# Two graph layers: label-weighted neighbour aggregation, then graph attention, with residuals

A Trainium2 kernel in raw Bass, and a series of changes to it. Each change is traced through the code, then its result is given.

The kernel handles 5000 rows as ten groups of 500, each group held as four overlapping tiles of 128 rows. In the first phase the tensor engine builds adjacency blocks and label products, the scalar engine turns the former into `mask`, the vector engine forms `gbuf`, and matmuls accumulate into `acc_a` while the previous group is normalised and projected. In the second phase each turn takes one group: positive and negative edge masks for 20 pairs of blocks are written into four-slot buffers by the scalar and vector engines and consumed by matmuls into `acc_b`. The scalar engine evacuates the sums, the vector engine adds them and forms the reciprocals by which the scalar engine scales them, and the sync engine stores the rows. Counted semaphores order all five instruction streams, with most counts derived from the group or turn number.

## The inputs

The reference program's inputs, by name, type and shape:

~~~text
x: float32 [5000, 128]
adj: float32 [5000, 5000]
L0_gnn_h0: float32 [5000, 128]
L0_gnn_y: float32 [5000, 16]
L1_gnn_cmt_weight: float32 [4096, 1]
L1_gnn_W: float32 [128, 128]
L1_gnn_a1: float32 [128, 1]
L1_gnn_a2: float32 [128, 1]
~~~

## The kernel

This version passes the check below. Parts that the changes do not touch are left out, as marked.

~~~python
from contextlib import ExitStack
import concourse.bass as bass
from concourse import mybir
ALU = mybir.AluOpType
ACT = mybir.ActivationFunctionType
F32 = mybir.dt.float32
F16 = mybir.dt.float16
BF16 = mybir.dt.bfloat16
U8 = mybir.dt.uint8
AX = mybir.AxisListType
RMAX = bass.bass_isa.ReduceOp.max
P = 128
N = 5000
F = 128
C = 16
GROUPS = 10
GR = N // GROUPS
T = 4
ST = (GR - P) // (T - 1)
DUP = P - ST
NT = GROUPS * T
GW = T * P
HALF = GROUPS // 2
SLOTS = 5
EPS = 1e-5
L1_EPS = 1e-12
H_SCALE = 1024.0
B_SCALE = 16384.0
SLOPE = 0.2
MIX = 0.9
PAIRS = NT // 2
FIRST = 2 * T
EARLY = NT - T
EARLY_PAIRS = 2
TAIL = (range(0, T - 1), range(T - 1, T))
NEG_ACT = (5, 9, 14)
F1 = F + 1
TW = 2 * F1 + 1
HT_STEPS, WH_STEPS = (26, 28), (30, 32)
def graph_layers(nc, x, adj, h0, y, w, a1, a2, out, spill, f1_dram):
    with ExitStack() as ctx:
        def sb(name, shape, dt=F32):
            return ctx.enter_context(nc.sbuf_tensor(name, shape, dt))
        def sem(name):
            return ctx.enter_context(nc.semaphore(name))
# ... lines 46 to 60 left out
        def at(lo, n, dt=F32):
            v = arena[:, lo:lo + n]
            return v if dt == F32 else v.bitcast(dt)
# ... lines 64 to 94 left out
        ps = ctx.enter_context(nc.psum_tensor("ps", [P, 8, 512], F32))
# ... lines 96 to 106 left out
        stats_set, var_set, std_set = sem("stats_set"), sem("var_set"), sem("std_set")
        za_set, za_split, h_set = sem("za_set"), sem("za_split"), sem("h_set")
        h0_in, h0_added = sem("h0_in"), sem("h0_added")
        adj_in = [sem(f"adj_in{i}") for i in range(SLOTS)]
        blk_t, blk_y = sem("blk_t"), sem("blk_y")
        mask_set, g_set = sem("mask_set"), sem("g_set")
        group_done, staged_a, summed_a = sem("group_done"), sem("staged_a"), sem("summed_a")
        x1_set, spilled = sem("x1_set"), sem("spilled")
        var1_set, std1_set, zb_set = sem("var1_set"), sem("std1_set"), sem("zb_set")
        ht_raw, ht_set, wh_raw, wh_out = sem("ht_raw"), sem("ht_set"), sem("wh_raw"), sem("wh_out")
        hs_set, f1t_raw, f1t_set, f1_out, f1_in = (
            sem("hs_set"), sem("f1t_raw"), sem("f1t_set"), sem("f1_out"), sem("f1_in"))
        hsb_set, mean_raw, mw_set = sem("hsb_set"), sem("mean_raw"), sem("mw_set")
# ... lines 120 to 130 left out
        dve_turn, f12_set = sem("dve_turn"), sem("f12_set")
        def rows(src, row0, width, col0=0, ncols=None):
            v = src[bass.ds(row0, GR), :] if not isinstance(row0, int) else src[row0:row0 + GR, :]
            return bass.AP(tensor=v.tensor, offset=v.offset + col0,
                           ap=[[width, P], [ST * width, T], [1, ncols or width]])
        def of_turn(q):
            return (q + HALF) % GROUPS
        def dsn(i, n):
            return slice(i, i + n) if isinstance(i, int) else bass.ds(i, n)
        def one(v, i):
            return v[:, dsn(i, 1)].rearrange("p k c -> p (k c)")
        block = ctx.enter_context(nc.Block())
        @block.sync
        def _(sp):
            def load_f1(q):
                flat = f1_dram[of_turn(q) * T:(of_turn(q) + 1) * T, :]
                sp.dma_start(f1b[:, q % HALF * GW:(q % HALF + 1) * GW],
                             bass.AP(tensor=flat.tensor, offset=flat.offset, ap=[[0, P], [1, GW]])
                             ).then_inc(f1_in, 16)
            for g in range(GROUPS):
                sp.dma_start(xs[:, g * T:(g + 1) * T, :], rows(x, g * GR, F)).then_inc(x_in[g], 16)
            for g in range(GROUPS):
                if g:
                    sp.wait_ge(h0_added, g)
                else:
                    sp.wait_ge(h_set, GROUPS)
                sp.dma_start(h0buf, rows(h0, g * GR, F)).then_inc(h0_in, 16)
                if g < HALF:
                    sp.wait_ge(mask_set, (g + 1) * NT)
                    sp.dma_start(spill[g], mask[:, g].rearrange("p k c -> p (k c)")
                                 ).then_inc(spilled, 16)
                    sp.wait_ge(spilled, (g + 1) * 16)
            sp.wait_ge(f1t_set, 1)
            sp.dma_start(f1_dram[0:EARLY, :], f1t[0][0:EARLY, :]).then_inc(f1_out, 16)
            sp.wait_ge(f1_out, 16)
            for q in range(HALF - 1):
                if q:
                    sp.wait_ge(f1_in, q * 16)
                load_f1(q)
            sp.wait_ge(f1t_set, 2)
            sp.dma_start(f1_dram[EARLY:NT, :], f1t[1][0:NT - EARLY, :]).then_inc(f1_out, 16)
            sp.wait_ge(f1_out, 32)
            sp.wait_ge(f1_in, (HALF - 1) * 16)
            load_f1(HALF - 1)
            for q in range(GROUPS):
                if q < HALF:
                    sp.wait_ge(v_set, (q + 1) * PAIRS)
                    sp.dma_start(mask[:, q].rearrange("p k c -> p (k c)"), spill[q]).then_inc(reloaded, 16)
                    sp.wait_ge(f1_in, (q + HALF) * 16)
                    load_f1(q + HALF)
                    sp.wait_ge(reloaded, (q + 1) * 16)
                if q == HALF - 1:
                    done = range(HALF)
                elif q >= HALF:
                    done = (q,)
                else:
                    done = ()
                for d in done:
                    sp.wait_ge(out_ready, d + (len(TAIL) if d == GROUPS - 1 else 1))
                    g = (d + HALF) % GROUPS
                    o = out[g * GR:(g + 1) * GR, :]
                    sp.dma_start(bass.AP(tensor=o.tensor, offset=o.offset,
                                         ap=[[F, ST], [ST * F, T], [1, F]]),
                                 xs[0:ST, g * T:(g + 1) * T, :]).then_inc(out_done, 16)
                    sp.dma_start(out[g * GR + T * ST:(g + 1) * GR, :], xs[ST:P, g * T + T - 1, :]
                                 ).then_inc(out_done, 16)
            sp.wait_ge(out_done, 16 * 2 * GROUPS)
        @block.gpsimd
        def _(pool):
            nc.gpsimd.memset(ident[:], 0.0).then_inc(pool_step, 1)
            nc.gpsimd.memset(identb[:], 0.0).then_inc(pool_step, 1)
            nc.gpsimd.memset(const[:, 0:1], EPS).then_inc(const_set, 1)
            nc.gpsimd.memset(const[:, 1:2], -2.0).then_inc(const_set, 1)
            pool.wait_ge(pool_step, 2)
            for i, done in ((ident, ident_set), (identb, identb_set)):
                nc.gpsimd.affine_select(out=i[:], in_=i[:], compare_op=ALU.not_equal, fill=1.0,
                                        base=0, pattern=[[-1, P]], channel_multiplier=1).then_inc(done, 1)
            nc.gpsimd.memset(const[:, 3:4], 1.0).then_inc(const_set, 1)
            pool.wait_ge(x_in[4], 16)
            def load(g, i):
                pool.dma_start(abuf[:, i % SLOTS], rows(adj, g * GR, N, i * GR, GR)
                               ).then_inc(adj_in[i % SLOTS], 16)
            def add_parts(p):
                pool.wait_ge(staged_a, p * 2 + 2)
                nc.gpsimd.tensor_tensor(sums_a[:, :, 0:F], sums_a[:, :, 0:F], sums_a[:, :, F1:F + F1],
                                        ALU.add).then_inc(summed_a, 1)
            def low_h(c):
                pool.wait_ge(za_split, 2 * c + 2)
                hg = hm[:, c * T:(c + 1) * T]
                nc.gpsimd.tensor_tensor(hg[:, :, F1:F + F1], za[:, c % 2], hg[:, :, 0:F], ALU.subtract
                                        ).then_inc(h_set, 1)
            for i in range(SLOTS):
                load(0, i)
            low_h(0)
            for i in range(GROUPS):
                if i + 1 < GROUPS:
                    low_h(i + 1)
                pool.wait_ge(blk_t, (i + 1) * T)
                load(0 if i + SLOTS < GROUPS else 1, (i + SLOTS) % GROUPS)
            add_parts(0)
            with pool.Fori(1, GROUPS - 1) as g:
                for i in range(GROUPS):
                    pool.wait_ge(blk_t, g * NT + (i + 1) * T)
                    load(g if i + SLOTS < GROUPS else g + 1, (i + SLOTS) % GROUPS)
                add_parts(g)
            for i in range(SLOTS):
                pool.wait_ge(blk_t, (GROUPS - 1) * NT + (i + 1) * T)
                load(GROUPS - 1, i + SLOTS)
            add_parts(GROUPS - 1)
            for i in range(2):
                pool.wait_ge(pm_set, i + 1)
                nc.gpsimd.partition_all_reduce(gm[:, i:i + 1], pm[:, i:i + 1], P, RMAX).then_inc(gm_set, 1)
            pool.wait_ge(bw_set, 1)
            for c in range(GROUPS):
                if c:
                    pool.wait_ge(xm_set, c)
                nc.gpsimd.tensor_tensor(
                    zs[:, :, 1, :], wh[:, c * T:(c + 1) * T, 0:F1],
                    dwc[:, c * T:(c + 1) * T].unsqueeze(2).to_broadcast([P, T, F1]), ALU.mult
                    ).then_inc(zx_set, 1)
        @block.tensor
        def _(pe):
# ... lines 253 to 276 left out
            def labels(g, k):
                nc.tensor.matmul(bY[k % 2], yt[0:C, k * P:(k + 1) * P], yt[0:C, dsn(g * GW, GW)],
                                 start=True, stop=True).then_inc(blk_y, 1)
            def add(g, k, first):
                if first and k % T == 0:
                    pe.wait_ge(h_set, k // T + 1)
                pe.wait_ge(g_set, g * NT + (k + 1))
                for t in range(T):
                    if k == 0 and not first and t % 2 == 0:
                        pe.wait_ge(staged_a, g * 2 + (t // 2 - 1))
                    last = nc.tensor.matmul(acc_a[:, t, :], gbuf[:, k % 4, t * P:(t + 1) * P],
                                            hm[:, k, 0:F + F1], start=(k == 0), stop=(k == NT - 1))
                    if k == NT - 1 and t % 2:
                        last.then_inc(group_done, 1)
            def transpose_h(p, part, bank=bP):
                pe.wait_ge(zb_set, p + 1)
                for t in (2 * part, 2 * part + 1):
                    last = nc.tensor.transpose(bank[:, t * P:(t + 1) * P], zb[:, t, :], ident[:])
                last.then_inc(ht_raw, 1)
            def project(p, part, bank=bP):
                pe.wait_ge(ht_set, p * 2 + (part + 1))
                for i in range(2):
                    t = 2 * part + i
                    last = nc.tensor.matmul(bank[:, i * (F + 2):(i + 1) * (F + 2)], hT[:, t * P:(t + 1) * P],
                                            wx[:], start=True, stop=True)
                last.then_inc(wh_raw, 1)
            def group_a(g, first=False, final=False):
                for k in range(NT):
                    ahead = (g if k + 2 < NT else g + 1, (k + 2) % NT)
                    going = not (final and k + 2 >= NT)
                    if not first:
                        if k - 1 in HT_STEPS:
                            pe.wait_ge(ht_set, g * 2 + (HT_STEPS.index(k - 1) - 1))
                        if k - 1 in WH_STEPS:
                            pe.wait_ge(wh_out, g * 2 + (WH_STEPS.index(k - 1) - 1))
                    if going:
                        fill(*ahead)
                    if not first and k in (*HT_STEPS, *WH_STEPS):
                        pe.wait_ge(mask_set, g * NT + (k + 2))
                        if k in HT_STEPS:
                            transpose_h(g - 1, HT_STEPS.index(k))
                        else:
                            project(g - 1, WH_STEPS.index(k))
                    if k == 0 and not first:
                        pe.wait_ge(g_set, g * NT + (k + 1))
                        labels(*ahead)
                    add(g, k, first)
                    if going and (k or first):
                        labels(*ahead)
# ... lines 326 to 339 left out
            pe.wait_ge(f1t_set, 1)
            for part in range(2):
                project(GROUPS - 1, part, bY[part])
            pe.wait_ge(f12_set, 2)
            nc.tensor.transpose(ps[0:NT - EARLY, 0, 0:P], f1c[:, EARLY:NT], ident[:]).then_inc(f1t_raw, 1)
            pe.wait_ge(f1t_set, 2)
            pe.wait_ge(staged_a, GROUPS * 2)
            def mean_wh():
                pe.wait_ge(hsb_set, 1)
                nc.tensor.matmul(ps[:, 2, 0:F], hsb, wx[:, 0:F], start=True, stop=True).then_inc(mean_raw, 1)
                pe.wait_ge(mw_set, 1)
            mean_wh()
            def turn(q, first=False):
                for p in range(PAIRS):
                    if first and p % 2 == 0:
                        pe.wait_ge(xm_set, p // 2 + 1)
                    pe.wait_ge(mp_set, q * PAIRS + (p + 1))
                    pe.wait_ge(mn_set, q * PAIRS + (p + 1))
                    for t in range(T):
                        if p == 0 and not first:
                            pe.wait_ge(evac, q * T + (t + 1 - T))
                        for j in range(2):
                            k = 2 * p + j
                            for m, src in enumerate((mpos, mneg)):
                                last = nc.tensor.matmul(
                                    acc_b[:, t, m, :], src[:, p % 4, j, t * P:(t + 1) * P],
                                    xm[:, k, m].rearrange("p h c -> p (h c)"),
                                    start=(k == 0), stop=(k == NT - 1))
                        if p == PAIRS - 1:
                            last.then_inc(tile_done, 1)
                    if p < PAIRS - 1:
                        last.then_inc(m_used, 1)
                    else:
                        pe.wait_ge(tile_done, q * T + T)
                        pe.sem_inc(m_used, 1)
# ... lines 375 to 378 left out
        def _(act):
# ... lines 380 to 386 left out
            def deviation_0(i, lo, hi):
                act.wait_ge(var_set, i + 1)
                nc.scalar.activation(inv[:, lo:hi], mv[:, lo:hi, 1], ACT.Sqrt, bias=const[:, 0:1]
                                     ).then_inc(std_set, 1)
            act.wait_ge(const_set, 3)
            deviation_0(0, 0, FIRST)
            for g in range(GROUPS):
                act.wait_ge(yt_raw, g + 1)
                nc.scalar.copy(yt[0:C, g * GW:(g + 1) * GW], ps[0:C, g % 2, :]).then_inc(yt_set, 1)
            act.wait_ge(wT_raw, 1)
            nc.scalar.copy(wT, ps[:, 4, 0:F]).then_inc(wT_set, 1)
            act.wait_ge(wa_raw, 1)
            nc.scalar.copy(wx[:, F:F + 2], ps[:, 5, 0:2]).then_inc(wx_set, 1)
            nc.scalar.copy(wx[:, 0:F], wraw).then_inc(wx_set, 1)
            def high_h(c):
                act.wait_ge(za_set, c + 1)
                nc.scalar.activation(hm[:, c * T:(c + 1) * T, 0:F], za[:, c % 2], ACT.Relu, scale=H_SCALE
                                     ).then_inc(za_split, 1)
            def full_h(c):
                nc.scalar.activation(za[:, c % 2], za[:, c % 2], ACT.Relu, scale=H_SCALE
                                     ).then_inc(za_split, 1)
            def stage_a(p):
                for b in range(2):
                    act.wait_ge(group_done, p * 2 + (b + 1))
                    nc.scalar.copy(sums_a[:, 2 * b:2 * b + 2, :], acc_a[:, 2 * b:2 * b + 2, :]
                                   ).then_inc(staged_a, 1)
            def deviation(p):
                act.wait_ge(var1_set, p + 1)
                nc.scalar.activation(inv[:, dsn(p * T, T)], mv[:, dsn(p * T, T), 1], ACT.Sqrt,
                                     bias=const[:, 0:1]).then_inc(std1_set, 1)
            def relu_h(p, part, bank=bP):
                act.wait_ge(ht_raw, p * 2 + (part + 1))
                c = slice(2 * part * P, 2 * (part + 1) * P)
                nc.scalar.activation(hT[:, c], bank[:, c], ACT.Relu).then_inc(ht_set, 1)
            def collect(p, part, bank=bP):
                act.wait_ge(wh_raw, p * 2 + (part + 1))
                nc.scalar.copy(wh[:, dsn(p * T + 2 * part, 2), :],
                               bank[:, 0:2 * (F + 2)].rearrange("p (t c) -> p t c", t=2)
                               ).then_inc(wh_out, 1)
            def group_a(g, first=False, over=False):
                for k in range(NT):
                    if k == 0 and over:
                        act.wait_ge(spilled, g * 16 - 16 * (HALF - 1))
                    act.wait_ge(blk_t, g * NT + (k + 1))
                    nc.scalar.activation(mask[:, dsn(g % HALF, 1), k, :].rearrange("p s c -> p (s c)"),
                                         bT[k % 2], ACT.Copy, scale=2.0).then_inc(mask_set, 1)
                    if first and k % T < 2 and k // T + 1 < GROUPS:
                        (high_h, full_h)[k % T](k // T + 1)
                    if not first:
                        if k == 1:
                            stage_a(g - 1)
                        if k == 17:
                            deviation(g - 1)
                        if k - 2 in HT_STEPS:
                            relu_h(g - 1, HT_STEPS.index(k - 2))
                        if k - 2 in WH_STEPS:
                            collect(g - 1, WH_STEPS.index(k - 2))
            high_h(0)
            full_h(0)
            deviation_0(1, FIRST, NT)
            group_a(0, first=True)
            with act.Fori(1, HALF) as g:
                group_a(g)
            with act.Fori(HALF, GROUPS) as g:
                group_a(g, over=True)
            stage_a(GROUPS - 1)
            act.wait_ge(f1t_raw, 1)
            nc.scalar.copy(f1t[0][0:EARLY, :], ps[0:EARLY, 2, 0:P]).then_inc(f1t_set, 1)
            deviation(GROUPS - 1)
            nc.scalar.activation(const[:, 2:3], const[:, 0:1], ACT.Exp)
            for part, bank in enumerate((bP, ps[:, 0, :])):
                relu_h(GROUPS - 1, part, bank)
            for part in range(2):
                collect(GROUPS - 1, part, bY[part])
            def hi_features(c):
                if c:
                    act.wait_ge(xm_set, c)
                for t in range(T):
                    k = c * T + t
                    last = nc.scalar.activation(zs[:, t, 0, :], wh[:, k, 0:F1], ACT.Copy,
                                                scale=bwc[:, k:k + 1])
                last.then_inc(zx_set, 1)
                act.wait_ge(zx_set, 2 * c + 2)
                nc.scalar.copy(xm[:, c * T:(c + 1) * T, :, 0, :], zs).then_inc(zx_hi, 1)
            def positive(q, p, first):
                act.wait_ge(v_set, q * PAIRS + (p + 1))
                if p >= 4 or not first:
                    act.wait_ge(m_used, q * PAIRS + (p - 3))
                if p in NEG_ACT and not first:
                    done = 2 * (NEG_ACT.index(p) - len(NEG_ACT))
                    per = 2 * len(NEG_ACT)
                    nc.scalar.activation(mneg[:, p % 4], vbuf[:, p % 4], ACT.Abs, bias=const[:, 1:2]
                                         ).then_inc(neg_step, 1)
                    act.wait_ge(neg_step, q * per + (done + 1))
                    nc.scalar.activation(mneg[:, p % 4], mneg[:, p % 4], ACT.Relu, bias=const[:, 3:4],
                                         scale=-1.0).then_inc(neg_step, 1)
                    act.wait_ge(neg_step, q * per + (done + 2))
                nc.scalar.activation(mpos[:, p % 4], vbuf[:, p % 4], ACT.Relu, bias=const[:, 1:2]
                                     ).then_inc(mp_set, 1)
            def evacuate(q):
                act.wait_ge(stage_free, q + 1)
                g4 = of_turn(q) * T
                for t in range(T):
                    act.wait_ge(tile_done, q * T + (t + 1))
                    for m, factor in enumerate((ac, cc)):
                        last = nc.scalar.activation(raw[m][:, t].rearrange("p h c -> p (h c)"),
                                                    acc_b[:, t, m, :], ACT.Copy,
                                                    scale=factor[:, dsn(g4 + t, 1)])
                    last.then_inc(evac, 1)
            def edgeless(q, part=0, tiles=range(T)):
                act.wait_ge(none_set, q + 1 + part)
                for t in tiles:
                    last = nc.scalar.activation(raw[1][:, t, 0, 0:F], mw, ACT.Copy,
                                                scale=den[:, 0, t:t + 1])
                last.then_inc(mean_in, 1)
            def divide(q, part=0, tiles=range(T)):
                act.wait_ge(rec_b, q + 1 + part)
                for t in tiles:
                    last = nc.scalar.activation(num[:, t, 0:F], num[:, t, 0:F], ACT.Relu, scale=rec[:, t:t + 1])
                last.then_inc(relu_set, 1)
            def turn(q, first=False):
                for p in range(PAIRS):
                    if p >= EARLY_PAIRS or not first:
                        positive(q, p, first)
                    if not first:
                        if p == 0:
                            act.wait_ge(ac_set, 2)
                            evacuate(q - 1)
                        if p == 10:
                            act.wait_ge(mw_set, 1)
                            edgeless(q - 1)
                        if p == 13:
                            divide(q - 1)
                    if first and p % 2 == 0 and p // 2 + 1 < GROUPS:
                        hi_features(p // 2 + 1)
                    if first and p == 1:
                        act.wait_ge(row_set, 2)
                        nc.scalar.activation(ac, ac, ACT.Exp).then_inc(ac_set, 1)
                        nc.scalar.activation(cc, cc, ACT.Exp).then_inc(ac_set, 1)
            positive(0, 0, True)
            act.wait_ge(sm_set, 2)
            nc.scalar.activation(bcol, f2c, ACT.Exp, bias=sm[:, 0:1]).then_inc(bd_set, 1)
            nc.scalar.activation(dcol, f2c, ACT.Exp, bias=sm[:, 1:2], scale=SLOPE).then_inc(bd_set, 1)
            act.wait_ge(f1t_raw, 2)
            nc.scalar.copy(f1t[1][0:NT - EARLY, :], ps[0:NT - EARLY, 0, 0:P]).then_inc(f1t_set, 1)
            for p in range(1, EARLY_PAIRS):
                positive(0, p, True)
            act.wait_ge(bw_set, 1)
            hi_features(0)
            turn(0, first=True)
            with act.Fori(1, GROUPS) as q:
                turn(q)
            evacuate(GROUPS - 1)
            for i, tiles in enumerate(TAIL):
                edgeless(GROUPS - 1, i, tiles)
                divide(GROUPS - 1, i, tiles)
        @block.vector
        def _(dve):
            step = [0]
            def chain(ins):
                step[0] += 1
                ins.then_inc(dve_step, 1)
                dve.wait_ge(dve_step, step[0])
            chain(nc.vector.memset(hm[:, :, F:F1], 1.0))
            nc.vector.memset(hm[0:DUP].rearrange("p (g t) c -> p g t c", t=T)[:, :, 1:T, F], 0.0)
            def statistics(g):
                if g < GROUPS:
                    dve.wait_ge(x_in[g], 16)
                    for k in range(g * T, g * T + T):
                        last = nc.vector.bn_stats(stats[:, k, :], xs[:, k, :])
                    last.then_inc(stats_set, 1)
            def aggregate(g):
                dve.wait_ge(stats_set, g + 1)
                for k in range(g * T, g * T + T):
                    last = nc.vector.bn_aggr(mv[:, k, :], stats[:, k, :])
                if g in (FIRST // T - 1, GROUPS - 1):
                    last.then_inc(var_set, 1)
            def newton(lo, n):
                i, t, v = inv[:, lo:lo + n], tmp[:, 0:n], mv[:, lo:lo + n, 1]
                chain(nc.vector.reciprocal(t, i))
                chain(nc.vector.scalar_tensor_tensor(t, v, EPS, t, ALU.add, ALU.mult))
                chain(nc.vector.tensor_tensor(t, t, i, ALU.add))
                chain(nc.vector.tensor_scalar(t, t, 0.5, None, ALU.mult))
                chain(nc.vector.reciprocal(i, t))
                chain(nc.vector.memset(i[0:DUP].rearrange("p (g t) -> p g t", t=T)[:, :, 1:T], 0.0))
            def normalise(dst, g, tiles=range(T)):
                for t in tiles:
                    k = g * T + t
                    last = nc.vector.tensor_scalar(dst[:, t, :], one(xs, k), mv[:, dsn(k, 1), 0],
                                                   inv[:, dsn(k, 1)], ALU.subtract, ALU.mult)
                return last
            def rows_0(c, tiles=range(T)):
                if c >= 2 and 0 in tiles:
                    dve.wait_ge(h_set, c - 1)
                last = normalise(za[:, c % 2], c, tiles)
                if T - 1 in tiles:
                    last.then_inc(za_set, 1)
            def recip(p):
                dve.wait_ge(staged_a, p * 2 + 2)
                nc.vector.tensor_scalar(rec[:], sums_a[:, :, F], L1_EPS, H_SCALE / MIX, ALU.max, ALU.mult
                                        ).then_inc(prep, 1)
            def recip2(p):
                dve.wait_ge(prep, p * PREP + 1)
                nc.vector.reciprocal(rec[:], rec[:]).then_inc(prep, 1)
            def add_h0(p):
                dve.wait_ge(h0_in, p * 16 + 16)
                xg = xs[:, dsn(p * T, T), :].rearrange("p t c -> p (t c)")
                nc.vector.scalar_tensor_tensor(xg, h0buf.rearrange("p t c -> p (t c)"), 1.0 - MIX, xg,
                                               ALU.mult, ALU.add).then_inc(h0_added, 1)
            def update(p, t):
                if t == 0:
                    dve.wait_ge(h0_added, p + 1)
                    dve.wait_ge(prep, p * PREP + 2)
                    dve.wait_ge(summed_a, p + 1)
                xk = one(xs, p * T + t)
                nc.vector.scalar_tensor_tensor(xk, sums_a[:, t, 0:F], rec[:, t:t + 1], xk,
                                               ALU.mult, ALU.add).then_inc(x1_set, 1)
            def moments(p, t):
                dve.wait_ge(x1_set, p * T + (t + 1))
                dve.sem_inc(dve_turn, 1)
                nc.vector.bn_stats(stats1[:, t, :], one(xs, p * T + t)).then_inc(prep, 1)
            def gather(p):
                dve.wait_ge(prep, p * PREP + 6)
                dve.sem_inc(dve_turn, 1)
                for t in range(T):
                    last = nc.vector.bn_aggr(mv1[:, t, :], stats1[:, t, :])
                last.then_inc(prep, 1)
            def keep(p):
                dve.wait_ge(prep, p * PREP + 7)
                nc.vector.tensor_copy(mv[:, dsn(p * T, T), :], mv1[:, :, :]).then_inc(var1_set, 1)
            def newton_step(p, i):
                if i == 0:
                    dve.wait_ge(std1_set, p + 1)
                else:
                    dve.wait_ge(prep, p * PREP + (7 + i))
                dve.sem_inc(dve_turn, 1)
                for n, make in enumerate(NEWTON):
                    if n == i:
                        make(inv[:, dsn(p * T, T)], tmp[:, 0:T], mv[:, dsn(p * T, T), 1]).then_inc(prep, 1)
            NEWTON = (
                lambda i, t, v: nc.vector.reciprocal(t, i),
                lambda i, t, v: nc.vector.scalar_tensor_tensor(t, v, EPS, t, ALU.add, ALU.mult),
                lambda i, t, v: nc.vector.tensor_tensor(t, t, i, ALU.add),
                lambda i, t, v: nc.vector.tensor_scalar(t, t, 0.5, None, ALU.mult),
                lambda i, t, v: nc.vector.reciprocal(i, t),
            )
            PREP = 12
            def rows_h(p, half):
                if half == 0:
                    dve.wait_ge(prep, p * PREP + PREP)
                last = normalise(zb, p, (2 * half, 2 * half + 1))
                if half:
                    last.then_inc(zb_set, 1)
            def sum_h(p, part):
                dve.wait_ge(ht_set, p * 2 + (part + 1))
                hv = hT.rearrange("p (t c) -> p t c", t=T)
                last = nc.vector.tensor_reduce(hsum[:, dsn(p * 3 + part, 1)],
                                               hv[:, 2 * part:2 * part + 2, DUP:P], AX.XY, ALU.add)
                if part:
                    last = nc.vector.tensor_reduce(hsum[:, dsn(p * 3 + 2, 1)], hv[:, 0, 0:DUP], AX.X,
                                                   ALU.add)
                last.then_inc(hs_set, 1)
            def largest(p, part):
                dve.wait_ge(wh_out, p * 2 + (part + 1))
                nc.vector.tensor_reduce(top[:, dsn(p * 2 + part, 1)], wh[:, dsn(p * T + 2 * part, 2), 0:F],
                                        AX.XY, ALU.max, apply_absolute_value=True).then_inc(top_set, 1)
            PARTS = {
                2: lambda p: add_h0(p), 3: lambda p: recip(p), 4: lambda p: recip2(p),
                5: lambda p: update(p, 0), 6: lambda p: update(p, 1),
                7: lambda p: update(p, 2), 8: lambda p: update(p, 3),
                9: lambda p: moments(p, 0), 10: lambda p: moments(p, 1),
                11: lambda p: moments(p, 2), 12: lambda p: moments(p, 3),
                13: lambda p: gather(p), 15: lambda p: keep(p),
                19: lambda p: newton_step(p, 0), 20: lambda p: newton_step(p, 1),
                21: lambda p: newton_step(p, 2), 22: lambda p: newton_step(p, 3),
                23: lambda p: newton_step(p, 4), 24: lambda p: rows_h(p, 0), 25: lambda p: rows_h(p, 1),
                HT_STEPS[0] + 3: lambda p: sum_h(p, 0), HT_STEPS[1] + 3: lambda p: sum_h(p, 1),
                WH_STEPS[0] + 3: lambda p: largest(p, 0), WH_STEPS[1] + 3: lambda p: largest(p, 1),
            }
            def group_a(g, first=False):
                for k in range(NT):
                    dve.wait_ge(mask_set, g * NT + (k + 1))
                    dve.wait_ge(blk_y, g * NT + (k + 1))
                    m = mask[:, dsn(g % HALF, 1), k, :].rearrange("p s c -> p (s c)")
                    nc.vector.scalar_tensor_tensor(gbuf[:, k % 4, :], m, 0.5, bY[k % 2],
                                                   ALU.mult, ALU.mult).then_inc(g_set, 1)
                    if first and k // T + 2 < GROUPS:
                        rows_0(k // T + 2, (k % T,))
                    if not first and k in PARTS:
                        PARTS[k](g - 1)
# ... lines 677 to 706 left out
            def negative(q, p, first):
                dve.wait_ge(v_set, q * PAIRS + (p + 1))
                if p in NEG_ACT and not first:
                    dve.wait_ge(mn_set, q * PAIRS + p)
                    dve.sem_inc(mn_set, 1)
                    return
                if p >= 4 or not first:
                    dve.wait_ge(m_used, q * PAIRS + (p - 3))
                nc.vector.tensor_scalar(mneg[:, p % 4], vbuf[:, p % 4], 2.0, None, ALU.is_equal
                                        ).then_inc(mn_set, 1)
            def columns(lo, hi):
                nc.vector.tensor_copy(f12.rearrange("p (c k) -> p c k", c=2)[:, :, lo:hi],
                                      wh[:, lo:hi, F:F + 2].rearrange("p k c -> p c k")
                                      ).then_inc(f12_set, 1)
                chain(nc.vector.tensor_scalar(nf2[:, lo:hi], wh[:, lo:hi, F + 1], -1.0, None, ALU.mult))
# ... lines 722 to 756 left out
            chain(nc.vector.tensor_scalar(hs1, hs1, 1.0 / N, None, ALU.mult))
            nc.vector.tensor_scalar(hsb, ident[:], 0.0, hs1, ALU.mult, ALU.add).then_inc(hsb_set, 1)
            dve.wait_ge(mean_raw, 1)
            nc.vector.tensor_scalar(mw, ps[:, 2, 0:F], sm[:, 3:4], None, ALU.mult).then_inc(mw_set, 1)
            def low_features(c):
                dve.wait_ge(zx_hi, c + 1)
                xg = xm[:, c * T:(c + 1) * T]
                nc.vector.tensor_tensor(xg[:, :, :, 1, :], zs, xg[:, :, :, 0, :], ALU.subtract
                                        ).then_inc(xm_set, 1)
            FIN = 5
            def add_sums(q):
                dve.wait_ge(evac, q * T + T)
                nc.vector.tensor_tensor(raw[0], raw[0], raw[1], ALU.add).then_inc(fin, 1)
            def add_low(q):
                dve.wait_ge(fin, q * FIN + 1)
                nc.vector.tensor_tensor(num, num, raw[0][:, :, 1, :], ALU.add).then_inc(fin, 1)
            def edgeless(q):
                dve.wait_ge(fin, q * FIN + 2)
                nc.vector.tensor_scalar(den[:, 0, :], num[:, :, F], 0.0, None, ALU.is_equal
                                        ).then_inc(none_set, 1)
            def whole(q):
                dve.wait_ge(none_set, q + 1)
                nc.vector.tensor_tensor(den[:, 1, :], num[:, :, F], den[:, 0, :], ALU.add
                                        ).then_inc(fin, 1)
            def invert(q):
                dve.wait_ge(fin, q * FIN + 3)
                nc.vector.reciprocal(den[:, 1, :], den[:, 1, :]).then_inc(fin, 1)
            def scale_rec(q):
                dve.wait_ge(fin, q * FIN + 4)
                nc.vector.tensor_scalar(rec[:], den[:, 1, :], sm[:, 2:3], None, ALU.mult).then_inc(fin, 1)
            def add_mean(q):
                dve.wait_ge(mean_in, q + 1)
                dve.wait_ge(fin, q * FIN + 5)
                nc.vector.tensor_tensor(num[:, :, 0:F], num[:, :, 0:F], raw[1][:, :, 0, 0:F], ALU.add
                                        ).then_inc(rec_b, 1)
            def result(q):
                dve.wait_ge(relu_set, q + 1)
                xg = xs[:, dsn(of_turn(q) * T, T), :]
                nc.vector.tensor_tensor(xg, xg, num[:, :, 0:F], ALU.add).then_inc(out_ready, 1)
            def free_stage(q):
                dve.wait_ge(out_ready, q + 1)
                dve.sem_inc(stage_free, 1)
            RESULT = {
                4: lambda q: add_sums(q), 7: lambda q: add_low(q), 8: lambda q: edgeless(q),
                9: lambda q: whole(q), 10: lambda q: invert(q), 11: lambda q: scale_rec(q),
                12: lambda q: add_mean(q), 16: lambda q: result(q), 18: lambda q: free_stage(q),
            }
            def turn(q, first=False, back=False):
                for p in range(PAIRS + 1):
                    if p == 0 and back:
                        dve.wait_ge(reloaded, q * 16 - 16 * (HALF - 1))
                    if p == 0 and not first:
                        dve.wait_ge(f1_in, q * 16 + 16)
                    early = first and p < EARLY_PAIRS
                    if p < PAIRS and not early:
                        compare(q, p, first)
                    if first and p % 2 == 0 and p < PAIRS:
                        low_features(p // 2)
                    if not first and p in RESULT:
                        RESULT[p](q - 1)
                    if p > 0 and not (first and p - 1 < EARLY_PAIRS):
                        negative(q, p - 1, first)
            turn(0, first=True)
            dve.wait_ge(xm_set, GROUPS)
            dve.sem_inc(stage_free, 1)
            with dve.Fori(1, HALF) as q:
                turn(q)
            with dve.Fori(HALF, GROUPS) as q:
                turn(q, back=True)
            for i, tiles in enumerate(TAIL):
                ts = slice(tiles[0], tiles[-1] + 1)
                dve.wait_ge(evac, (GROUPS - 1) * T + ts.stop)
                chain(nc.vector.tensor_tensor(raw[0][:, ts], raw[0][:, ts], raw[1][:, ts], ALU.add))
                chain(nc.vector.tensor_tensor(num[:, ts], num[:, ts], raw[0][:, ts, 1, :], ALU.add))
                nc.vector.tensor_scalar(den[:, 0, ts], num[:, ts, F], 0.0, None, ALU.is_equal
                                        ).then_inc(none_set, 1)
                dve.wait_ge(none_set, GROUPS + i)
                chain(nc.vector.tensor_tensor(den[:, 1, ts], num[:, ts, F], den[:, 0, ts], ALU.add))
                chain(nc.vector.reciprocal(den[:, 1, ts], den[:, 1, ts]))
                chain(nc.vector.tensor_scalar(rec[:, ts], den[:, 1, ts], sm[:, 2:3], None, ALU.mult))
                dve.wait_ge(mean_in, GROUPS + i)
                nc.vector.tensor_tensor(num[:, ts, 0:F], num[:, ts, 0:F], raw[1][:, ts, 0, 0:F], ALU.add
                                        ).then_inc(rec_b, 1)
            for i, tiles in enumerate(TAIL):
                ts = slice(tiles[0], tiles[-1] + 1)
                k = of_turn(GROUPS - 1) * T
                dve.wait_ge(relu_set, GROUPS + i)
                xg = xs[:, k + ts.start:k + ts.stop, :]
                nc.vector.tensor_tensor(xg, xg, num[:, ts, 0:F], ALU.add).then_inc(out_ready, 1)
_INS = ["x", "adj", "L0_gnn_h0", "L0_gnn_y", "L1_gnn_W", "L1_gnn_a1", "L1_gnn_a2"]
def kernel(**inputs):
    import numpy as _np
    import concourse.bacc as _bacc
    from concourse.bass_utils import run_bass_kernel_spmd as _run
    nc = _bacc.Bacc("TRN2", target_bir_lowering=False, num_devices=1)
    arrays, args = {}, []
    for name in _INS:
        a = _np.ascontiguousarray(inputs[name])
        arrays[f"in_{name}_dram"] = a
        args.append(nc.dram_tensor(f"in_{name}_dram", a.shape, mybir.dt.from_np(a.dtype),
                                   kind="ExternalInput").ap())
    out = nc.dram_tensor("out_0_dram", (N, F), F32, kind="ExternalOutput").ap()
    spill = nc.dram_tensor("mask_spill", (HALF, P, NT * GW), U8, kind="Internal").ap()
    f1_dram = nc.dram_tensor("f1_row", (NT, P), F32, kind="Internal").ap()
    graph_layers(nc, *args, out, spill, f1_dram)
    r = _run(nc, [arrays], core_ids=[0])
    return r.results[0]["out_0_dram"]
~~~

## The check

Each version is built for the chip and then run in the instruction-level simulator with its race detector on. The run must end, and the outputs must be finite and agree with the reference within bounds. A version can fail by a data race (a PSUM bank conflict among them), a semaphore race, a deadlock, NaN or inf, wrong values, a read of memory that it has not written, or a refusal by the build. The simulator fills memory that was never written with NaN and refuses most reads of bytes that still belong to an earlier tile.

## Change 1, to the kernel above

This one passes the check and is taken as given; some later changes start from it.

~~~diff
--- before.py
+++ after.py
@@ -32,8 +32,7 @@
 FIRST = 2 * T
 EARLY = NT - T
 EARLY_PAIRS = 2
-TAIL = (range(0, T - 1), range(T - 1, T))
-NEG_ACT = (5, 9, 14)
+NEG_ACT = (10, 13, 16)
 F1 = F + 1
 TW = 2 * F1 + 1
 HT_STEPS, WH_STEPS = (26, 28), (30, 32)
@@ -186,7 +185,7 @@
                 else:
                     done = ()
                 for d in done:
-                    sp.wait_ge(out_ready, d + (len(TAIL) if d == GROUPS - 1 else 1))
+                    sp.wait_ge(out_ready, d + 1)
                     g = (d + HALF) % GROUPS
                     o = out[g * GR:(g + 1) * GR, :]
                     sp.dma_start(bass.AP(tensor=o.tensor, offset=o.offset,
@@ -398,11 +397,10 @@
             act.wait_ge(wa_raw, 1)
             nc.scalar.copy(wx[:, F:F + 2], ps[:, 5, 0:2]).then_inc(wx_set, 1)
             nc.scalar.copy(wx[:, 0:F], wraw).then_inc(wx_set, 1)
-            def high_h(c):
+            def split_h(c):
                 act.wait_ge(za_set, c + 1)
                 nc.scalar.activation(hm[:, c * T:(c + 1) * T, 0:F], za[:, c % 2], ACT.Relu, scale=H_SCALE
                                      ).then_inc(za_split, 1)
-            def full_h(c):
                 nc.scalar.activation(za[:, c % 2], za[:, c % 2], ACT.Relu, scale=H_SCALE
                                      ).then_inc(za_split, 1)
             def stage_a(p):
@@ -430,8 +428,8 @@
                     act.wait_ge(blk_t, g * NT + (k + 1))
                     nc.scalar.activation(mask[:, dsn(g % HALF, 1), k, :].rearrange("p s c -> p (s c)"),
                                          bT[k % 2], ACT.Copy, scale=2.0).then_inc(mask_set, 1)
-                    if first and k % T < 2 and k // T + 1 < GROUPS:
-                        (high_h, full_h)[k % T](k // T + 1)
+                    if first and k % T == 1 and k // T + 1 < GROUPS:
+                        split_h(k // T + 1)
                     if not first:
                         if k == 1:
                             stage_a(g - 1)
@@ -441,8 +439,7 @@
                             relu_h(g - 1, HT_STEPS.index(k - 2))
                         if k - 2 in WH_STEPS:
                             collect(g - 1, WH_STEPS.index(k - 2))
-            high_h(0)
-            full_h(0)
+            split_h(0)
             deviation_0(1, FIRST, NT)
             group_a(0, first=True)
             with act.Fori(1, HALF) as g:
@@ -450,10 +447,10 @@
             with act.Fori(HALF, GROUPS) as g:
                 group_a(g, over=True)
             stage_a(GROUPS - 1)
+            deviation(GROUPS - 1)
+            nc.scalar.activation(const[:, 2:3], const[:, 0:1], ACT.Exp)
             act.wait_ge(f1t_raw, 1)
             nc.scalar.copy(f1t[0][0:EARLY, :], ps[0:EARLY, 2, 0:P]).then_inc(f1t_set, 1)
-            deviation(GROUPS - 1)
-            nc.scalar.activation(const[:, 2:3], const[:, 0:1], ACT.Exp)
             for part, bank in enumerate((bP, ps[:, 0, :])):
                 relu_h(GROUPS - 1, part, bank)
             for part in range(2):
@@ -493,9 +490,9 @@
                                                     acc_b[:, t, m, :], ACT.Copy,
                                                     scale=factor[:, dsn(g4 + t, 1)])
                     last.then_inc(evac, 1)
-            def edgeless(q, part=0, tiles=range(T)):
-                act.wait_ge(none_set, q + 1 + part)
-                for t in tiles:
+            def edgeless(q):
+                act.wait_ge(none_set, q + 1)
+                for t in range(T):
                     last = nc.scalar.activation(raw[1][:, t, 0, 0:F], mw, ACT.Copy,
                                                 scale=den[:, 0, t:t + 1])
                 last.then_inc(mean_in, 1)
@@ -537,9 +534,8 @@
             with act.Fori(1, GROUPS) as q:
                 turn(q)
             evacuate(GROUPS - 1)
-            for i, tiles in enumerate(TAIL):
-                edgeless(GROUPS - 1, i, tiles)
-                divide(GROUPS - 1, i, tiles)
+            edgeless(GROUPS - 1)
+            divide(GROUPS - 1)
         @block.vector
         def _(dve):
             step = [0]
@@ -797,9 +793,9 @@
                 dve.wait_ge(out_ready, q + 1)
                 dve.sem_inc(stage_free, 1)
             RESULT = {
-                4: lambda q: add_sums(q), 7: lambda q: add_low(q), 8: lambda q: edgeless(q),
-                9: lambda q: whole(q), 10: lambda q: invert(q), 11: lambda q: scale_rec(q),
-                12: lambda q: add_mean(q), 16: lambda q: result(q), 18: lambda q: free_stage(q),
+                4: lambda q: add_sums(q), 5: lambda q: add_low(q), 6: lambda q: edgeless(q),
+                7: lambda q: whole(q), 8: lambda q: invert(q), 9: lambda q: scale_rec(q),
+                10: lambda q: add_mean(q), 14: lambda q: result(q), 16: lambda q: free_stage(q),
             }
             def turn(q, first=False, back=False):
                 for p in range(PAIRS + 1):
@@ -823,26 +819,8 @@
                 turn(q)
             with dve.Fori(HALF, GROUPS) as q:
                 turn(q, back=True)
-            for i, tiles in enumerate(TAIL):
-                ts = slice(tiles[0], tiles[-1] + 1)
-                dve.wait_ge(evac, (GROUPS - 1) * T + ts.stop)
-                chain(nc.vector.tensor_tensor(raw[0][:, ts], raw[0][:, ts], raw[1][:, ts], ALU.add))
-                chain(nc.vector.tensor_tensor(num[:, ts], num[:, ts], raw[0][:, ts, 1, :], ALU.add))
-                nc.vector.tensor_scalar(den[:, 0, ts], num[:, ts, F], 0.0, None, ALU.is_equal
-                                        ).then_inc(none_set, 1)
-                dve.wait_ge(none_set, GROUPS + i)
-                chain(nc.vector.tensor_tensor(den[:, 1, ts], num[:, ts, F], den[:, 0, ts], ALU.add))
-                chain(nc.vector.reciprocal(den[:, 1, ts], den[:, 1, ts]))
-                chain(nc.vector.tensor_scalar(rec[:, ts], den[:, 1, ts], sm[:, 2:3], None, ALU.mult))
-                dve.wait_ge(mean_in, GROUPS + i)
-                nc.vector.tensor_tensor(num[:, ts, 0:F], num[:, ts, 0:F], raw[1][:, ts, 0, 0:F], ALU.add
-                                        ).then_inc(rec_b, 1)
-            for i, tiles in enumerate(TAIL):
-                ts = slice(tiles[0], tiles[-1] + 1)
-                k = of_turn(GROUPS - 1) * T
-                dve.wait_ge(relu_set, GROUPS + i)
-                xg = xs[:, k + ts.start:k + ts.stop, :]
-                nc.vector.tensor_tensor(xg, xg, num[:, ts, 0:F], ALU.add).then_inc(out_ready, 1)
+            for p in sorted(RESULT):
+                RESULT[p](GROUPS - 1)
 _INS = ["x", "adj", "L0_gnn_h0", "L0_gnn_y", "L1_gnn_W", "L1_gnn_a1", "L1_gnn_a2"]
 def kernel(**inputs):
     import numpy as _np
~~~

## Change 2, on top of change 1

~~~diff
--- before.py
+++ after.py
@@ -32,7 +32,8 @@
 FIRST = 2 * T
 EARLY = NT - T
 EARLY_PAIRS = 2
-NEG_ACT = (10, 13, 16)
+TAIL = (range(0, T - 1), range(T - 1, T))
+NEG_ACT = (5, 9, 14)
 F1 = F + 1
 TW = 2 * F1 + 1
 HT_STEPS, WH_STEPS = (26, 28), (30, 32)
@@ -185,7 +186,7 @@
                 else:
                     done = ()
                 for d in done:
-                    sp.wait_ge(out_ready, d + 1)
+                    sp.wait_ge(out_ready, d + (len(TAIL) if d == GROUPS - 1 else 1))
                     g = (d + HALF) % GROUPS
                     o = out[g * GR:(g + 1) * GR, :]
                     sp.dma_start(bass.AP(tensor=o.tensor, offset=o.offset,
@@ -397,10 +398,11 @@
             act.wait_ge(wa_raw, 1)
             nc.scalar.copy(wx[:, F:F + 2], ps[:, 5, 0:2]).then_inc(wx_set, 1)
             nc.scalar.copy(wx[:, 0:F], wraw).then_inc(wx_set, 1)
-            def split_h(c):
+            def high_h(c):
                 act.wait_ge(za_set, c + 1)
                 nc.scalar.activation(hm[:, c * T:(c + 1) * T, 0:F], za[:, c % 2], ACT.Relu, scale=H_SCALE
                                      ).then_inc(za_split, 1)
+            def full_h(c):
                 nc.scalar.activation(za[:, c % 2], za[:, c % 2], ACT.Relu, scale=H_SCALE
                                      ).then_inc(za_split, 1)
             def stage_a(p):
@@ -428,8 +430,8 @@
                     act.wait_ge(blk_t, g * NT + (k + 1))
                     nc.scalar.activation(mask[:, dsn(g % HALF, 1), k, :].rearrange("p s c -> p (s c)"),
                                          bT[k % 2], ACT.Copy, scale=2.0).then_inc(mask_set, 1)
-                    if first and k % T == 1 and k // T + 1 < GROUPS:
-                        split_h(k // T + 1)
+                    if first and k % T < 2 and k // T + 1 < GROUPS:
+                        (high_h, full_h)[k % T](k // T + 1)
                     if not first:
                         if k == 1:
                             stage_a(g - 1)
@@ -439,7 +441,8 @@
                             relu_h(g - 1, HT_STEPS.index(k - 2))
                         if k - 2 in WH_STEPS:
                             collect(g - 1, WH_STEPS.index(k - 2))
-            split_h(0)
+            high_h(0)
+            full_h(0)
             deviation_0(1, FIRST, NT)
             group_a(0, first=True)
             with act.Fori(1, HALF) as g:
@@ -447,10 +450,10 @@
             with act.Fori(HALF, GROUPS) as g:
                 group_a(g, over=True)
             stage_a(GROUPS - 1)
+            act.wait_ge(f1t_raw, 1)
+            nc.scalar.copy(f1t[0][0:EARLY, :], ps[0:EARLY, 2, 0:P]).then_inc(f1t_set, 1)
             deviation(GROUPS - 1)
             nc.scalar.activation(const[:, 2:3], const[:, 0:1], ACT.Exp)
-            act.wait_ge(f1t_raw, 1)
-            nc.scalar.copy(f1t[0][0:EARLY, :], ps[0:EARLY, 2, 0:P]).then_inc(f1t_set, 1)
             for part, bank in enumerate((bP, ps[:, 0, :])):
                 relu_h(GROUPS - 1, part, bank)
             for part in range(2):
@@ -490,9 +493,9 @@
                                                     acc_b[:, t, m, :], ACT.Copy,
                                                     scale=factor[:, dsn(g4 + t, 1)])
                     last.then_inc(evac, 1)
-            def edgeless(q):
-                act.wait_ge(none_set, q + 1)
-                for t in range(T):
+            def edgeless(q, part=0, tiles=range(T)):
+                act.wait_ge(none_set, q + 1 + part)
+                for t in tiles:
                     last = nc.scalar.activation(raw[1][:, t, 0, 0:F], mw, ACT.Copy,
                                                 scale=den[:, 0, t:t + 1])
                 last.then_inc(mean_in, 1)
@@ -534,8 +537,9 @@
             with act.Fori(1, GROUPS) as q:
                 turn(q)
             evacuate(GROUPS - 1)
-            edgeless(GROUPS - 1)
-            divide(GROUPS - 1)
+            for i, tiles in enumerate(TAIL):
+                edgeless(GROUPS - 1, i, tiles)
+                divide(GROUPS - 1, i, tiles)
         @block.vector
         def _(dve):
             step = [0]
~~~

The change restores `TAIL` in the sync and scalar streams, the separate `high_h` and `full_h`, the earlier `f1t` copy and `NEG_ACT = (5, 9, 14)`, while the vector stream is unchanged. Two things are to be checked: whether `za_split` counts both writes before `low_h` reads, and whether `none_set`, `rec_b` and `out_ready` reach the counts awaited in the last turn.

`high_h(c)` and `full_h(c)` each add one to `za_split`, after writing `hm` and after rewriting `za[:, c % 2]`. `low_h(c)` waits for `2 * c + 2`, the total of both calls for chunks 0 to c, and the Trainium skill's PSUM page states that the ScalarE queue is strict FIFO. That place holds.

The vector `edgeless` runs in turns 1 to 9 and once from `sorted(RESULT)`, so `none_set` ends at 10. In the scalar tail, part 0 takes that count and gives `mean_in` 10; `add_mean` gives `rec_b` 10, `divide` part 0 gives `relu_set` 10, `result` gives `out_ready` 10, and `free_stage` ends the vector stream. Part 1 then waits for `none_set` 9 + 1 + 1 = 11, with nothing left to raise it. The sync engine waits for `out_ready` 9 + 2 = 11, likewise unreachable.

A second fault is that `add_mean` and `result` also take tile 3, which the scalar engine has not treated. The sync engine stops ahead of that store, so the stall is met first.

Verdict: it deadlocks.

Result: the version deadlocked.

~~~text
DeadlockException: Deadlock detected!
simulate(): machine quiescent with 7 timeline(s) still parked — deadlock:
  The program has branches, so an instruction said to be still to come may never run.
  Core 0: ACT is stuck at I-3953 (Activation, kernel.py:499): none_set (Sem179) is 10 and must be >= 11. Everything found on this core that adds to it has run; DVE I-5708 (TensorScalarPtr, kernel.py:775) is the last in program order.
  Core 0: SP is stuck at I-165 (DMACopy, kernel.py:192): out_ready (Sem186) is 10 and must be >= 11. Everything found on this core that adds to it has run; DVE I-5719 (TensorTensor, kernel.py:795) is the last in program order.
[cut]
~~~

## Change 3, on top of change 1

~~~diff
--- before.py
+++ after.py
@@ -32,7 +32,8 @@
 FIRST = 2 * T
 EARLY = NT - T
 EARLY_PAIRS = 2
-NEG_ACT = (10, 13, 16)
+TAIL = (range(0, T - 1), range(T - 1, T))
+NEG_ACT = (5,9,13)
 F1 = F + 1
 TW = 2 * F1 + 1
 HT_STEPS, WH_STEPS = (26, 28), (30, 32)
@@ -109,7 +110,8 @@
         adj_in = [sem(f"adj_in{i}") for i in range(SLOTS)]
         blk_t, blk_y = sem("blk_t"), sem("blk_y")
         mask_set, g_set = sem("mask_set"), sem("g_set")
-        group_done, staged_a, summed_a = sem("group_done"), sem("staged_a"), sem("summed_a")
+        group_done, summed_a = sem("group_done"), sem("summed_a")
+        staged_a, staged_v = sem("staged_a"), sem("staged_v")
         x1_set, spilled = sem("x1_set"), sem("spilled")
         var1_set, std1_set, zb_set = sem("var1_set"), sem("std1_set"), sem("zb_set")
         ht_raw, ht_set, wh_raw, wh_out = sem("ht_raw"), sem("ht_set"), sem("wh_raw"), sem("wh_out")
@@ -496,9 +498,9 @@
                     last = nc.scalar.activation(raw[1][:, t, 0, 0:F], mw, ACT.Copy,
                                                 scale=den[:, 0, t:t + 1])
                 last.then_inc(mean_in, 1)
-            def divide(q, part=0, tiles=range(T)):
-                act.wait_ge(rec_b, q + 1 + part)
-                for t in tiles:
+            def divide(q):
+                act.wait_ge(rec_b, q + 1)
+                for t in range(T):
                     last = nc.scalar.activation(num[:, t, 0:F], num[:, t, 0:F], ACT.Relu, scale=rec[:, t:t + 1])
                 last.then_inc(relu_set, 1)
             def turn(q, first=False):
@@ -509,10 +511,10 @@
                         if p == 0:
                             act.wait_ge(ac_set, 2)
                             evacuate(q - 1)
-                        if p == 10:
+                        if p == 8:
                             act.wait_ge(mw_set, 1)
                             edgeless(q - 1)
-                        if p == 13:
+                        if p == 11:
                             divide(q - 1)
                     if first and p % 2 == 0 and p // 2 + 1 < GROUPS:
                         hi_features(p // 2 + 1)
~~~

The change sets `NEG_ACT` to `(5,9,13)`, runs the scalar `edgeless` and `divide` at pairs 8 and 11, drops `divide`'s part arguments, and declares `TAIL` and `staged_v`. Two things are to be checked: whether `none_set` and `rec_b` can reach the awaited counts at those pairs without a circular wait, and whether each `mneg` slot is consumed before its next writer, on either engine, starts.

Vector step 6 of turn q raises `none_set` to q, which the scalar engine awaits at pair 8. Up to that step the vector engine needs `evac` q*4 from pair 0, and its `negative` calls reach pair 4, needing `m_used` q*20+1. `add_mean` at step 10 waits for `mean_in` q from pair 8 and raises `rec_b` to q; `divide` asks for it at pair 11. `positive(q, 11, first)` before it needs `m_used` q*20+8, so pair 7, whose `negative` lies in step 8. `result` at step 14 follows `relu_set`. Each wait looks to an earlier step, and the sync count stays `d + 1`.

`mneg` has four slots, and pairs 5, 9 and 13 all use slot 1. Both engines wait for `m_used` q*20+p-3 before writing, which means pair p-4 is consumed; pair 17 on the vector engine thus waits for pair 13. For pair 1 the count is q*20-2, which covers pair 17 of the turn before. A scalar-written slot reaches the matmuls only after `mp_set`, raised behind both `neg_step` waits.

Verdict: it passes the check.

Result: the version passed the check.

## Change 4, on top of change 3

~~~diff
--- before.py
+++ after.py
@@ -32,8 +32,7 @@
 FIRST = 2 * T
 EARLY = NT - T
 EARLY_PAIRS = 2
-TAIL = (range(0, T - 1), range(T - 1, T))
-NEG_ACT = (5,9,13)
+NEG_ACT = (10, 13, 16)
 F1 = F + 1
 TW = 2 * F1 + 1
 HT_STEPS, WH_STEPS = (26, 28), (30, 32)
@@ -110,8 +109,7 @@
         adj_in = [sem(f"adj_in{i}") for i in range(SLOTS)]
         blk_t, blk_y = sem("blk_t"), sem("blk_y")
         mask_set, g_set = sem("mask_set"), sem("g_set")
-        group_done, summed_a = sem("group_done"), sem("summed_a")
-        staged_a, staged_v = sem("staged_a"), sem("staged_v")
+        group_done, staged_a, summed_a = sem("group_done"), sem("staged_a"), sem("summed_a")
         x1_set, spilled = sem("x1_set"), sem("spilled")
         var1_set, std1_set, zb_set = sem("var1_set"), sem("std1_set"), sem("zb_set")
         ht_raw, ht_set, wh_raw, wh_out = sem("ht_raw"), sem("ht_set"), sem("wh_raw"), sem("wh_out")
~~~

The change sets `NEG_ACT` back to `(10, 13, 16)` and removes `TAIL` and `staged_v`, keeping the scalar `edgeless` and `divide` at pairs 8 and 11. Two things are to be checked: whether no remaining code refers to `TAIL` or `staged_v`, and whether the `neg_step` and `m_used` waits in `positive` can be met around `edgeless` and `divide` at the new pairs.

In the version it starts from, the sync engine waits with `d + 1`, the scalar stream ends with `edgeless(GROUPS - 1)` and `divide(GROUPS - 1)`, and the vector stream ends with `sorted(RESULT)`. `add_parts`, `recip` and `stage_a` use `staged_a`, which the restored tuple still declares. The two removed names served no statement.

`neg_step` is raised twice per listed pair, six times per turn from turn 1 on. In turn q pair 10 awaits 6q-5 and 6q-4, pair 13 awaits 6q-3 and 6q-2, pair 16 awaits 6q-1 and 6q; each count equals the scalar engine's own increments so far.

`positive` at pairs 10, 13 and 16 needs `m_used` q*20+7, q*20+10 and q*20+13, so pairs 6, 9 and 12, whose `negative` calls lie in vector steps 7, 10 and 13. Step 10 runs `add_mean` ahead of its `negative`, and `add_mean` waits for `mean_in` q from pair 8, already past. `divide` at pair 11 then finds `rec_b` q, and `result` at step 14 finds `relu_set` q. No wait looks forward.

Verdict: it passes the check.

Result: the version passed the check.

## Change 5, to the kernel above

This one passes the check and is taken as given; later changes start from it.

~~~diff
--- before.py
+++ after.py
@@ -33,7 +33,7 @@
 EARLY = NT - T
 EARLY_PAIRS = 2
 TAIL = (range(0, T - 1), range(T - 1, T))
-NEG_ACT = (5, 9, 14)
+NEG_ACT = (5,9,13)
 F1 = F + 1
 TW = 2 * F1 + 1
 HT_STEPS, WH_STEPS = (26, 28), (30, 32)
@@ -427,6 +427,8 @@
                 for k in range(NT):
                     if k == 0 and over:
                         act.wait_ge(spilled, g * 16 - 16 * (HALF - 1))
+                    if not first and k - 2 in HT_STEPS:
+                        relu_h(g - 1, HT_STEPS.index(k - 2))
                     act.wait_ge(blk_t, g * NT + (k + 1))
                     nc.scalar.activation(mask[:, dsn(g % HALF, 1), k, :].rearrange("p s c -> p (s c)"),
                                          bT[k % 2], ACT.Copy, scale=2.0).then_inc(mask_set, 1)
@@ -435,10 +437,8 @@
                     if not first:
                         if k == 1:
                             stage_a(g - 1)
-                        if k == 17:
+                        if k == 15:
                             deviation(g - 1)
-                        if k - 2 in HT_STEPS:
-                            relu_h(g - 1, HT_STEPS.index(k - 2))
                         if k - 2 in WH_STEPS:
                             collect(g - 1, WH_STEPS.index(k - 2))
             high_h(0)
@@ -509,13 +509,13 @@
                     if p >= EARLY_PAIRS or not first:
                         positive(q, p, first)
                     if not first:
-                        if p == 0:
+                        if p == 1:
                             act.wait_ge(ac_set, 2)
                             evacuate(q - 1)
-                        if p == 10:
+                        if p == 9:
                             act.wait_ge(mw_set, 1)
                             edgeless(q - 1)
-                        if p == 13:
+                        if p == 14:
                             divide(q - 1)
                     if first and p % 2 == 0 and p // 2 + 1 < GROUPS:
                         hi_features(p // 2 + 1)
@@ -588,11 +588,14 @@
             def recip2(p):
                 dve.wait_ge(prep, p * PREP + 1)
                 nc.vector.reciprocal(rec[:], rec[:]).then_inc(prep, 1)
-            def add_h0(p):
+            def add_h0(p, half):
                 dve.wait_ge(h0_in, p * 16 + 16)
-                xg = xs[:, dsn(p * T, T), :].rearrange("p t c -> p (t c)")
-                nc.vector.scalar_tensor_tensor(xg, h0buf.rearrange("p t c -> p (t c)"), 1.0 - MIX, xg,
-                                               ALU.mult, ALU.add).then_inc(h0_added, 1)
+                xg = xs[:, dsn(p * T + 2 * half, 2), :].rearrange("p t c -> p (t c)")
+                last = nc.vector.scalar_tensor_tensor(
+                    xg, h0buf[:, 2 * half:2 * half + 2].rearrange("p t c -> p (t c)"), 1.0 - MIX, xg,
+                    ALU.mult, ALU.add)
+                if half:
+                    last.then_inc(h0_added, 1)
             def update(p, t):
                 if t == 0:
                     dve.wait_ge(h0_added, p + 1)
@@ -631,11 +634,11 @@
                 lambda i, t, v: nc.vector.reciprocal(i, t),
             )
             PREP = 12
-            def rows_h(p, half):
-                if half == 0:
+            def rows_h(p, t):
+                if t == 0:
                     dve.wait_ge(prep, p * PREP + PREP)
-                last = normalise(zb, p, (2 * half, 2 * half + 1))
-                if half:
+                last = normalise(zb, p, (t,))
+                if t == T - 1:
                     last.then_inc(zb_set, 1)
             def sum_h(p, part):
                 dve.wait_ge(ht_set, p * 2 + (part + 1))
@@ -651,15 +654,16 @@
                 nc.vector.tensor_reduce(top[:, dsn(p * 2 + part, 1)], wh[:, dsn(p * T + 2 * part, 2), 0:F],
                                         AX.XY, ALU.max, apply_absolute_value=True).then_inc(top_set, 1)
             PARTS = {
-                2: lambda p: add_h0(p), 3: lambda p: recip(p), 4: lambda p: recip2(p),
+                0: lambda p: add_h0(p, 0), 1: lambda p: add_h0(p, 1), 3: lambda p: recip(p), 4: lambda p: recip2(p),
                 5: lambda p: update(p, 0), 6: lambda p: update(p, 1),
                 7: lambda p: update(p, 2), 8: lambda p: update(p, 3),
                 9: lambda p: moments(p, 0), 10: lambda p: moments(p, 1),
                 11: lambda p: moments(p, 2), 12: lambda p: moments(p, 3),
-                13: lambda p: gather(p), 15: lambda p: keep(p),
-                19: lambda p: newton_step(p, 0), 20: lambda p: newton_step(p, 1),
-                21: lambda p: newton_step(p, 2), 22: lambda p: newton_step(p, 3),
-                23: lambda p: newton_step(p, 4), 24: lambda p: rows_h(p, 0), 25: lambda p: rows_h(p, 1),
+                13: lambda p: gather(p), 14: lambda p: keep(p),
+                17: lambda p: newton_step(p, 0), 18: lambda p: newton_step(p, 1),
+                19: lambda p: newton_step(p, 2), 20: lambda p: newton_step(p, 3),
+                21: lambda p: newton_step(p, 4), 22: lambda p: rows_h(p, 0), 23: lambda p: rows_h(p, 1),
+                24: lambda p: rows_h(p, 2), 25: lambda p: rows_h(p, 3),
                 HT_STEPS[0] + 3: lambda p: sum_h(p, 0), HT_STEPS[1] + 3: lambda p: sum_h(p, 1),
                 WH_STEPS[0] + 3: lambda p: largest(p, 0), WH_STEPS[1] + 3: lambda p: largest(p, 1),
             }
@@ -797,9 +801,9 @@
                 dve.wait_ge(out_ready, q + 1)
                 dve.sem_inc(stage_free, 1)
             RESULT = {
-                4: lambda q: add_sums(q), 7: lambda q: add_low(q), 8: lambda q: edgeless(q),
-                9: lambda q: whole(q), 10: lambda q: invert(q), 11: lambda q: scale_rec(q),
-                12: lambda q: add_mean(q), 16: lambda q: result(q), 18: lambda q: free_stage(q),
+                5: lambda q: add_sums(q), 6: lambda q: add_low(q), 7: lambda q: edgeless(q),
+                8: lambda q: whole(q), 9: lambda q: invert(q), 10: lambda q: scale_rec(q),
+                14: lambda q: add_mean(q), 18: lambda q: result(q), 19: lambda q: free_stage(q),
             }
             def turn(q, first=False, back=False):
                 for p in range(PAIRS + 1):
~~~

## Change 6, on top of change 5

~~~diff
--- before.py
+++ after.py
@@ -110,7 +110,8 @@
         adj_in = [sem(f"adj_in{i}") for i in range(SLOTS)]
         blk_t, blk_y = sem("blk_t"), sem("blk_y")
         mask_set, g_set = sem("mask_set"), sem("g_set")
-        group_done, staged_a, summed_a = sem("group_done"), sem("staged_a"), sem("summed_a")
+        group_done, summed_a = sem("group_done"), sem("summed_a")
+        staged_a, staged_v = sem("staged_a"), sem("staged_v")
         x1_set, spilled = sem("x1_set"), sem("spilled")
         var1_set, std1_set, zb_set = sem("var1_set"), sem("std1_set"), sem("zb_set")
         ht_raw, ht_set, wh_raw, wh_out = sem("ht_raw"), sem("ht_set"), sem("wh_raw"), sem("wh_out")
@@ -211,7 +212,8 @@
                 pool.dma_start(abuf[:, i % SLOTS], rows(adj, g * GR, N, i * GR, GR)
                                ).then_inc(adj_in[i % SLOTS], 16)
             def add_parts(p):
-                pool.wait_ge(staged_a, p * 2 + 2)
+                pool.wait_ge(staged_a, p + 1)
+                pool.wait_ge(staged_v, p + 1)
                 nc.gpsimd.tensor_tensor(sums_a[:, :, 0:F], sums_a[:, :, 0:F], sums_a[:, :, F1:F + F1],
                                         ALU.add).then_inc(summed_a, 1)
             def low_h(c):
@@ -283,7 +285,7 @@
                 pe.wait_ge(g_set, g * NT + (k + 1))
                 for t in range(T):
                     if k == 0 and not first and t % 2 == 0:
-                        pe.wait_ge(staged_a, g * 2 + (t // 2 - 1))
+                        pe.wait_ge(staged_v if t else staged_a, g)
                     last = nc.tensor.matmul(acc_a[:, t, :], gbuf[:, k % 4, t * P:(t + 1) * P],
                                             hm[:, k, 0:F + F1], start=(k == 0), stop=(k == NT - 1))
                     if k == NT - 1 and t % 2:
@@ -406,10 +408,8 @@
                 nc.scalar.activation(za[:, c % 2], za[:, c % 2], ACT.Relu, scale=H_SCALE
                                      ).then_inc(za_split, 1)
             def stage_a(p):
-                for b in range(2):
-                    act.wait_ge(group_done, p * 2 + (b + 1))
-                    nc.scalar.copy(sums_a[:, 2 * b:2 * b + 2, :], acc_a[:, 2 * b:2 * b + 2, :]
-                                   ).then_inc(staged_a, 1)
+                act.wait_ge(group_done, p * 2 + 1)
+                nc.scalar.copy(sums_a[:, 0:2, :], acc_a[:, 0:2, :]).then_inc(staged_a, 1)
             def deviation(p):
                 act.wait_ge(var1_set, p + 1)
                 nc.scalar.activation(inv[:, dsn(p * T, T)], mv[:, dsn(p * T, T), 1], ACT.Sqrt,
@@ -581,8 +581,12 @@
                 last = normalise(za[:, c % 2], c, tiles)
                 if T - 1 in tiles:
                     last.then_inc(za_set, 1)
+            def stage_v(p):
+                dve.wait_ge(group_done, p * 2 + 2)
+                nc.vector.tensor_copy(sums_a[:, 2:4, :], acc_a[:, 2:4, :]).then_inc(staged_v, 1)
             def recip(p):
-                dve.wait_ge(staged_a, p * 2 + 2)
+                dve.wait_ge(staged_a, p + 1)
+                dve.wait_ge(staged_v, p + 1)
                 nc.vector.tensor_scalar(rec[:], sums_a[:, :, F], L1_EPS, H_SCALE / MIX, ALU.max, ALU.mult
                                         ).then_inc(prep, 1)
             def recip2(p):
@@ -654,7 +658,7 @@
                 nc.vector.tensor_reduce(top[:, dsn(p * 2 + part, 1)], wh[:, dsn(p * T + 2 * part, 2), 0:F],
                                         AX.XY, ALU.max, apply_absolute_value=True).then_inc(top_set, 1)
             PARTS = {
-                0: lambda p: add_h0(p, 0), 1: lambda p: add_h0(p, 1), 3: lambda p: recip(p), 4: lambda p: recip2(p),
+                0: lambda p: stage_v(p), 1: lambda p: add_h0(p, 0), 2: lambda p: add_h0(p, 1), 3: lambda p: recip(p), 4: lambda p: recip2(p),
                 5: lambda p: update(p, 0), 6: lambda p: update(p, 1),
                 7: lambda p: update(p, 2), 8: lambda p: update(p, 3),
                 9: lambda p: moments(p, 0), 10: lambda p: moments(p, 1),
~~~

The change gives the second half of the `acc_a` copy to the vector engine as `stage_v`, with semaphore `staged_v`, so `stage_a` raises `staged_a` once per group. Two things are to be checked: whether `stage_v` has copied tiles 2 and 3 before `add` overwrites them in `acc_a`, and whether every wait on `staged_a` names a count that one increment per group reaches.

`stage_v(p)` waits for `group_done` p*2+2, raised by the tile-3 matmul of k = 39; the Trainium skill's TensorE page says matmuls complete in program order, so tile 2 is done too. In group g, `add` at k = 0 waits for `staged_v` g before tile 2, and `stage_v(g - 1)` raises that count. The copy is ahead of the overwrite.

`stage_a` runs at k = 1 of groups 1 to 9 and once more as `stage_a(GROUPS - 1)`: ten increments. `add_parts` and `recip` ask for p + 1, at most 10, and `add` for g, at most 9. The tensor stream still holds `pe.wait_ge(staged_a, GROUPS * 2)`, which asks for 20.

The tensor engine stops there, ahead of `mean_wh`, so `mean_raw` stays 0 and the vector engine stops at `dve.wait_ge(mean_raw, 1)`, ahead of `turn(0, first=True)`. `low_features(0)` never raises `xm_set` to 1, which `hi_features(1)` and the GPSIMD loop at c = 1 await, and the sync engine waits for `v_set` 20. The scalar stream has no `stage_a` call left, so nothing can move.

Verdict: it deadlocks.

Result: the version deadlocked.

~~~text
DeadlockException: Deadlock detected!
simulate(): machine quiescent with 34 timeline(s) still parked — deadlock:
  core 0 I-113: parked on SemWait { wait: SyncWait { sync_type: semaphore, id: 173, ant_name: Some("v_set"), wait_mode: sem_ge_imm, wait_value: Some(20), wait_reg: None }, receive_overhead_ns: 0 }
  core 0 I-1983: parked on SemWait { wait: SyncWait { sync_type: semaphore, id: 142, ant_name: Some("staged_a"), wait_mode: sem_ge_imm, wait_value: Some(20), wait_reg: None }, receive_overhead_ns: 12 }
  core 0 I-351: parked on SemWait { wait: SyncWait { sync_type: semaphore, id: 170, ant_name: Some("xm_set"), wait_mode: sem_ge_imm, wait_value: Some(1), wait_reg: None }, receive_overhead_ns: 35 }
[cut]
~~~
